# A change to a kernel

A Trainium2 kernel in raw Bass. Each change is traced through the code before it is run; then its result is given, and at the end why.

## The inputs

From the reference program:

~~~python
kernel_name = 'mk_seq_preln_d1_jaxref_r8_18ed53'
~~~

The reference program's inputs, by name, type and shape:

~~~text
L0_attn_x: float32 [4, 512, 128]
L0_attn_W_kqv: float32 [128, 384]
L0_attn_m: float32 [16, 1, 1]
L0_ffn_Wqkv: float32 [6, 128, 3072]
L0_ffn_q_scale: float32 [6, 64]
L0_ffn_k_scale: float32 [6, 64]
L0_ffn_Wo: float32 [6, 1024, 128]
L0_ffn_ln_g: float32 [6, 128]
L0_ffn_ln_b: float32 [6, 128]
L0_ffn_W1: float32 [6, 128, 682]
L0_ffn_b1: float32 [6, 682]
L0_ffn_W2: float32 [6, 341, 128]
L0_ffn_b2: float32 [6, 128]
~~~

## The kernel

This version passes the check below. Parts that the changes do not touch are left out, as marked.

~~~python
from contextlib import ExitStack
import numpy as np
import concourse.bass as bass
from concourse import mybir
F32 = mybir.dt.float32
F32R = mybir.dt.float32r
BF16 = mybir.dt.bfloat16
ALU = mybir.AluOpType
ACT = mybir.ActivationFunctionType
AX_X = mybir.AxisListType.X
P = 128
SEQS, TOK, D = 4, 512, 128
CHUNKS = TOK // P
HEADS = 16
GLOBAL_DIM = D // HEADS
GROUP = 4
SLOT = P // GROUP
MAX_ROW = 3 * GLOBAL_DIM + 4
GROUPS = SEQS * GROUP
STEPS = 2 * CHUNKS
WARM_BURST = 10
WARM_STEP = 1
DEPTH = 6
DIM_HEAD = 64
# ... lines 25 to 31 stand in the diff
NF = len(FFN_TILES)
BODIES = DEPTH * SEQS
HALVES = 2 * BODIES
LN_EPS = 1e-5
MASKED = -1e30
# ... lines 37 to 39 left out
MAX_ROWS = 64
def rotary_constants():
# ... lines 42 to 48 left out
    scale = base[None, :] ** power[:, None]
    scale = np.concatenate([scale, scale], -1).astype(np.float32)
# ... lines 51 to 57 left out
    return np.stack([np.concatenate([x.T, x.T], 0) for x in tables], 1).astype(np.float32)
def shape_constants():
    i = np.arange(P)[:, None]
    causal = np.where(np.arange(P)[None, :] <= i, 0.0, MASKED)
    part = np.arange(P)
    key = np.arange(2 * WINDOW)[None, None, :]
# ... lines 64 to 83 stand in the diff
    blocks = np.concatenate(strips, 1).astype(np.float32)
    eye = np.eye(P, dtype=np.float32)
# ... lines 86 to 93 stand in the diff
    low_q = ((row >= n) & (row < 2 * n)).astype(np.float32)
    low_k = ((row >= 2 * n) & (row < 3 * n)).astype(np.float32)
    real = (row < 3 * n).astype(np.float32)
# ... lines 97 to 107 left out
LOW_Q, LOW_K, SIGN_Q, SIGN_K, M_HI_Q, M_LO_Q, M_HI_K, M_LO_K, C_EPS, C_TINY, C_SHIFT, C_ZERO = range(12)
def build_program(nc, x, w_kqv, m, w_qkv, q_scale, k_scale, w_o, ln_g, ln_b, w_1, b_1, w_2, b_2,
                  rotary, masks, blocks, wide, out):
    with ExitStack() as ctx:
        def sb(name, shape, dt=F32):
            return ctx.enter_context(nc.sbuf_tensor(name, shape, dt))
        def sem(name):
            return ctx.enter_context(nc.semaphore(name))
# ... lines 116 to 132 stand in the diff
            return wide_sb[0:rows, SQUARES + 2 * TOK + i:SQUARES + 2 * TOK + i + 1]
        zero = const(C_ZERO)
        tab_sb = sb("tab_sb", [P, 2 * 4 * TOK])
        scales = sb("scales", [P, 2, DEPTH])
        vecs = sb("vecs", [P, 3, DEPTH])
        b1_sb = sb("b1_sb", [P, 2 * NF, DEPTH])
# ... lines 139 to 178 stand in the diff
        wk_pad = o_feat[:, 1, :]
        add_q = o_feat[:, 2:2 + GROUP, :]
# ... lines 181 to 185 left out
        m_cols = sq_flat[:, 16:16 + 4 * GROUP]
# ... lines 187 to 198 stand in the diff
        o_group = inv_flat[:, 3 * TOK:4 * TOK]
        pt_glob = rot[:].rearrange("p a g i t -> p (a g i t)")[:, 0:3 * GROUP * TOK].rearrange(
            "p (i r q) -> p i r q", i=3, r=GROUP)
# ... lines 202 to 208 stand in the diff
        blocks_sb = blocks_flat.rearrange("p (a b c) -> p a b c", a=3, b=GROUP)
# ... lines 210 to 212 left out
        s_zero = sem("zeroed")
# ... lines 214 to 220 stand in the diff
        p_w1 = sem("pool_w1")
# ... lines 222 to 256 left out
        s_xr = sem("x_shift_loaded")
        s_xc = sem("x_shift_high")
        s_xs = sem("xs_ready")
# ... lines 260 to 266 left out
        s_ln = sem("norm_ln")
        s_r = sem("rnorm")
        s_rd = sem("rnorm_stored")
        s_rb = sem("rnorm_spread")
# ... lines 271 to 277 stand in the diff
        s_nm = sem("max_rows_ready")
        s_st = sem("turned_scores")
        s_e = sem("probs_ready")
        s_sm = sem("sums_ready")
        s_lns = sem("sums_ln")
# ... lines 283 to 288 stand in the diff
        f_wo = sem("f_wo")
# ... lines 290 to 304 left out
        f_x = sem("f_x")
# ... lines 306 to 308 left out
        O_BANK, TURN_BANK = bank[6], bank[7]
# ... lines 310 to 318 left out
        PLACE = {step: at for at, step in enumerate(RING)}
# ... lines 320 to 331 left out
        TURNS = turn_order()
        NORMS = [x for x in TURNS if x[0] in "xy"]
        def ring_pair(phase, g, i):
            return ring[PLACE[phase, g, i] % 3]
        F_BANK, N_BANK = bank[6], bank[7]
# ... lines 337 to 344 stand in the diff
            sp.dma_start(x_tok[:], x.rearrange("b (c p) d -> p (b c) d", p=P)).then_inc(s_x, 16)
            sp.dma_start(wide_sb[:], wide).then_inc(s_const, 16)
            sp.dma_start(mask_raw, masks).then_inc(s_const, 16)
# ... lines 348 to 350 left out
            with nc.allow_non_contiguous_dma("sixteen numbers"):
                for r in range(3 * GLOBAL_DIM, 3 * GLOBAL_DIM + 4):
                    sp.dma_start(m_col[r:r + SLOT * (GROUP - 1) + 1:SLOT, :],
# ... lines 354 to 365 stand in the diff
            def load_wo(l):
                sp.dma_start(wo_sb[:], w_o[l, :, :].rearrange("(a p) n -> p a n", p=P)).then_inc(s_wo, 16)
            def load_w1(l, par):
                sp.dma_start(tab_sb[:, par * 4 * TOK:par * 4 * TOK + 2 * FFN], w_1[l, :, :]).then_inc(s_w1, 16)
            def load_w2(l):
                sp.dma_start(w2_sb[:, 0:NF - 1, :], w_2[l, 0:(NF - 1) * P, :].rearrange("(a p) n -> p a n", p=P)
# ... lines 372 to 384 stand in the diff
                    sp.wait_ge(s_rot, m)
                for a in range(2):
                    sp.dma_start(t_sin[a:P - 1 + a:2, :, :], sin_raw[1 - a:P - a:2, :, :]).then_inc(s_swap, 16)
            def store_norms(c, k):
# ... lines 389 to 391 left out
                sp.dma_start(r_rows[k, :, :], r_norm[0:P:SLOT // 2, :]).then_inc(s_rd, 16)
            def spread_norms(c, k):
                if some(c):
                    sp.wait_ge(s_fin, c)
                sp.wait_ge(s_rd, 16 * (c + 1))
# ... lines 397 to 414 stand in the diff
                for a in range(2):
                    n = 2 * g + a
                    nxt = not (last and s == SEQS - 1 and a == 1)
# ... lines 418 to 423 stand in the diff
                            spread_inverses(n - 1, 1 - a)
                        if i == 2 and nxt:
                            spread_norms(2 * n + 2, 0)
# ... lines 427 to 435 stand in the diff
                            sp.wait_ge(f_wo, SEQS * l)
# ... lines 437 to 443 left out
                        if s == 1 and not last and a == 1 and i == 2:
                            sp.wait_ge(s_w1s, l + 1)
                            load_tables(l + 1, 1 - par)
# ... lines 447 to 459 stand in the diff
                load_pair(0, pair)
            with nc.allow_non_contiguous_dma("per-feature parameters, once"):
                for i, src in enumerate((q_scale, k_scale)):
                    cols = src.rearrange("l d -> d l")
                    for h in range(2):
                        base = h * DIM_HEAD
                        for a in range(2):
                            sp.dma_start(scales[base + a:base + DIM_HEAD - 1 + a:2, i, :],
                                         cols[a * DIM_HEAD // 2:(a + 1) * DIM_HEAD // 2, :]).then_inc(s_par, 16)
# ... lines 469 to 478 left out
            sp.dma_start(x_rows, x_flat).then_inc(s_xst, 16)
# ... lines 480 to 489 left out
            for l in range(1, DEPTH - 1):
# ... lines 491 to 497 stand in the diff
                    i = s * CHUNKS + c
                    sp.wait_ge(o_e, i + 1)
                    sp.dma_start(out[s, c * P:(c + 1) * P, :], x_out[:, i, :]).then_inc(s_out, 16)
            sp.wait_ge(s_out, 16 * SEQS * CHUNKS)
# ... lines 502 to 504 left out
        def _(pool):
            pool.memset(m_col[:], 0.0).then_inc(s_zero, 1)
# ... lines 507 to 523 stand in the diff
                dst = rot[:, par, i, :, :]
                pool.tensor_tensor(dst, dst, t_sin[:], ALU.add).then_inc(s_rot, 1)
            def scale_out(n, g, a):
# ... lines 527 to 540 stand in the diff
            def split_w1(l, par):
                pool.wait_ge(s_w1, 16 * (l + 1))
                if some(l):
                    pool.wait_ge(f_h, 2 * NF * SEQS * l)
                raw = tab_sb[:, par * 4 * TOK:par * 4 * TOK + 2 * FFN]
                pool.tensor_tensor(w1_hi[:], raw, zero.to_broadcast([P, 2 * FFN]), ALU.add).then_inc(p_w1, 1)
                pool.wait_ge(p_w1, l + 1)
                pool.tensor_tensor(w1_lo[:], raw, w1_hi[:].bitcast(F32), ALU.subtract).then_inc(s_w1s, 1)
            def scale_tables(l, par):
                pool.wait_ge(s_traw, 16 * (l + 1))
                tables = tab_sb[:, par * 4 * TOK:(par + 1) * 4 * TOK].rearrange("p (i t) -> p i t", i=4)
                for k in range(2):
                    one = pool.tensor_tensor(tables[:, k:4:2, :], tables[:, k:4:2, :],
                                             scales[:, k, bass.ds(l, 1)].unsqueeze(2).to_broadcast([P, 2, TOK]), ALU.mult)
                one.then_inc(s_tab, 1)
            def body(l, s, par, first, last):
                g = SEQS * l + s
                for a in range(2):
                    n = 2 * g + a
                    nxt = not (last and s == SEQS - 1 and a == 1)
                    for i in range(4):
                        if nxt:
# ... lines 563 to 568 stand in the diff
                        if a == 0 and not (last and s == SEQS - 1):
# ... lines 570 to 576 left out
            def split_group(g, k):
                j = 2 * g + k
                pool.wait_ge(a_hi, j + 1)
                pool.tensor_tensor(part_hi[:], part_hi[:], (add_q, add_k)[k][:, g % GROUP, :], ALU.add).then_inc(a_mix, 1)
# ... lines 581 to 603 left out
        def _(pe):
            def three(dst, lhs, rhs, stop=True):
                (lh, ll), (rh, rl) = lhs, rhs
                pe.matmul(dst, lh, rh, start=True, stop=False)
                pe.matmul(dst, lh, rl, start=False, stop=False)
                return pe.matmul(dst, ll, rh, start=False, stop=True)
# ... lines 610 to 753 left out
            def project(g, a, par, i):
# ... lines 755 to 762 left out
                for k in range(2):
                    mm = three(bank[k][:], (w_hi[:, k, pair, :], w_lo[:, k, pair, :]), xs)
                mm.then_inc(s_p, 1)
            def norm2(n, c):
                pe.wait_ge(s_sq, 4 * n + 2 * c + 2)
                if c == 0:
                    pe.wait_ge(s_ve, 4 * n + 2)
                else:
                    pe.wait_ge(s_ve, 4 * n + 4)
                for t in range(4):
                    mm = pe.matmul(N_BANK[SLOT * t:SLOT * (t + 1), :], in_head, sq[:, t // 2, t % 2, :],
                                   start=True, stop=True)
                mm.then_inc(s_n2, 1)
# ... lines 776 to 786 stand in the diff
                    if some(n):
                        pe.wait_ge(s_nm, n)
# ... lines 789 to 801 stand in the diff
                if some(n):
                    pe.wait_ge(s_oe, 2 * n - 1 + u)
                dst = ring[1 + u]
# ... lines 805 to 807 left out
                for pair in range(2):
                    for i in range(CHUNKS):
                        for c in range(4):
                            for h in range(2):
                                rows = slice(DIM_HEAD * h, DIM_HEAD * (h + 1))
                                w = 4 * i + c
                                skip = WINDOW if w == 0 else 0
                                at = pair * 2 * P + i * 2 * WINDOW
                                q0, k0 = 2 * WINDOW * w + 1, 2 * WINDOW * (w - 1) + 1 + 2 * skip
                                mm = pe.matmul(dst[SLOT * c:SLOT * (c + 1), h, at + skip:at + 2 * WINDOW],
# ... lines 818 to 820 left out
                mm.then_inc(s_s, 1)
            def turn_max(n, last):
                pe.wait_ge(s_mx, 2 * n + 2)
# ... lines 824 to 877 stand in the diff
                    def run():
                        if half == 0:
                            pe.wait_ge(s_nrm, 4 * (f + 1))
# ... lines 881 to 886 stand in the diff
                            mm.then_inc(f_wo, 1)
                    return run
                def mean():
# ... lines 890 to 894 left out
                def up(i):
                    def run():
                        at, n = FFN_TILES[i % NF]
                        off = at + (FFN if i < NF else 0)
                        if i == 0:
                            pe.wait_ge(f_ylo, f + 1)
# ... lines 901 to 906 stand in the diff
                def down():
                    pe.wait_ge(f_he, 2 * NF * (f + 1))
                    pe.wait_ge(s_w2, 32 * (l + 1))
                    for j, (_, n) in enumerate(FFN_TILES):
                        mm = pe.matmul(F_BANK[:], w2_sb[0:n, j, :], gates[0:n, j, :], start=(j == 0),
                                       stop=(j == NF - 1))
                    mm.then_inc(f_w2, 1)
# ... lines 914 to 917 left out
            def body(g, par, new=True, old=True, last=False):
                mine = ffn_parts(g - 1) if new else {}
                late = ffn_parts(g - 2) if old else {}
                for a in range(2):
# ... lines 922 to 948 left out
                    turned_scores(n, a, 0)
                    if a == 0:
                        late.get("down", nothing)()
# ... lines 952 to 957 stand in the diff
                        mine.get("wo0", nothing)()
                    else:
                        mine.get("g0", nothing)()
# ... lines 961 to 972 stand in the diff
# ... lines 973 to 1004 left out
        def _(act):
# ... lines 1006 to 1080 left out
            def squares(n, i):
# ... lines 1082 to 1085 left out
                act.activation(sq[:, i % 2, :, :], ring[0][:], ACT.Square).then_inc(s_sq, 1)
            def rnorm(c):
# ... lines 1088 to 1090 left out
                act.activation(r_norm[:], N_BANK[:], ACT.Ln, bias=const(C_TINY), scale=float(2 ** NORM_SHIFT)
                               ).then_inc(s_ln, 1)
                act.wait_ge(s_ln, c + 1)
                act.activation(r_norm[:], r_norm[:], ACT.Exp, bias=const(C_SHIFT), scale=-0.5).then_inc(s_r, 1)
            def value_out(n, a, t):
                act.wait_ge(s_v, 4 * n + t + 1)
                if t == 0 and some(n - 1):
                    act.wait_ge(s_o, n - 1)
                act.activation(v_sb[:, a, t * TOK:(t + 1) * TOK], N_BANK[:], ACT.Copy).then_inc(s_ve, 1)
# ... lines 1100 to 1120 stand in the diff
                    act.wait_ge(f_cen, f + 1)
                    act.activation(sq_f, x_cen, ACT.Square).then_inc(f_sq, 1)
                def rstd_f_():
                    act.wait_ge(f_var, f + 1)
                    act.activation(rstd_f, F_BANK[:], ACT.Ln, bias=const(C_EPS)).then_inc(f_ln, 1)
                    act.wait_ge(f_ln, f + 1)
                    act.activation(rstd_f, rstd_f, ACT.Exp, scale=-0.5).then_inc(f_rstd, 1)
# ... lines 1128 to 1149 left out
            def body(g, new=True, old=True, first=False, last=False):
                mine = ffn_parts(g - 1) if new else {}
                late = ffn_parts(g - 2) if old else {}
                for a in range(2):
# ... lines 1154 to 1179 left out
                    exps(n, 0)
                    if not end:
# ... lines 1182 to 1193 stand in the diff
                squares(0, i)
# ... lines 1195 to 1210 left out
        def _(dve):
# ... lines 1212 to 1323 left out
            def rope(g, a, i):
# ... lines 1325 to 1332 left out
                at = (l % 2) * 4 * TOK
                both = ring[0][:].rearrange("p a t -> p (a t)")
# ... lines 1335 to 1341 stand in the diff
                dve.wait_ge(s_rb, 32 * (2 * n + c + 1))
                dve.wait_ge(s_rot, 4 * n + 2 * c + 2)
                dst = rot[:, a, 2 * c:2 * c + 2, :, :].rearrange("p g i t -> p (g i) t")
# ... lines 1345 to 1427 left out
                        mine.get("mid", nothing)()
# ... lines 1429 to 1435 stand in the diff
            body(0, new=False, old=False)
            body(1, old=False)
            for g in range(2, BODIES - 1):
# ... lines 1439 to 1468 left out
~~~

## The check

Each version is built for the chip and then run in the instruction-level simulator with its race detector on. The run must end, and the outputs must be finite and agree with the reference within bounds. A version can fail by a data race, a semaphore race, a deadlock, NaN or inf, wrong values, a read of memory that it has not written, or a refusal by the build. The simulator fills memory that was never written with NaN and refuses most reads of bytes that still belong to an earlier tile.

## Change 1, to the kernel above

~~~diff
--- before.py
+++ after.py
@@ -25,7 +25,9 @@
 INNER = HEADS * DIM_HEAD
 PAIRS = INNER // P
 WINDOW = 32
-BLOCKS = TOK // WINDOW
+KEYS = 64
+SPAN = KEYS + WINDOW
+STRIPS = TOK // P
 QK_SCALE = 8.0
 FFN = int(D * 4 * 2 / 3)
 FFN_TILES = [(j * P, min(P, FFN - j * P)) for j in range(-(-FFN // P))]
@@ -64,20 +66,15 @@
     query = (part % WINDOW)[:, None, None]
     window = (4 * np.arange(CHUNKS)[None, :, None] + (part // WINDOW)[:, None, None])
     by_query = np.where((key >= query) & (key <= query + WINDOW) & ((window > 0) | (key >= WINDOW)), 0.0, MASKED)
-    token = np.arange(TOK)[None, :]
-    own = np.arange(WINDOW)[:, None]
-    by_key = np.zeros((P, TOK))
-    for e in range(2):
-        ahead = (token - WINDOW * e) % (2 * WINDOW) - own
-        by_key[WINDOW * e:WINDOW * (e + 1)] = np.where((ahead >= 0) & (ahead <= WINDOW) & (token >= WINDOW * e),
-                                                       0.0, MASKED)
-    pick = np.zeros((P, 2, 2, P))
-    for e in range(2):
-        for h in range(2):
-            for k in range(WINDOW):
-                pick[WINDOW * e + k, e, h, k::WINDOW] = 1.0
-            for pair in range(GROUP):
-                pick[MAX_ROWS + 4 * (pair // 2) + 2 * h + pair % 2, e, h, WINDOW * pair:WINDOW * (pair + 1)] = 1.0
+    ahead = np.arange(SPAN)[None, :] - np.arange(KEYS)[:, None]
+    by_key = np.zeros((P, STRIPS, SPAN))
+    by_key[0:KEYS] = np.where((ahead >= 0) & (ahead <= WINDOW), 0.0, MASKED)[:, None, :]
+    by_key = by_key.reshape(P, -1)
+    pick = np.zeros((P, 8, P))
+    for head in range(8):
+        for c in range(2):
+            pick[np.arange(KEYS), head, KEYS * c + np.arange(KEYS)] = 1.0
+            pick[MAX_ROWS + SLOT * c + head, head, KEYS * c:KEYS * (c + 1)] = 1.0
     masks = np.concatenate([by_query.reshape(P, -1), np.eye(P), by_key, pick.reshape(P, -1)], 1).astype(np.float32)
     strips = [np.tile(a.reshape(GROUP, SLOT, P).transpose(1, 0, 2).reshape(SLOT, -1), (GROUP, 1))
               for a in (np.eye(P), causal, causal.T)]
@@ -86,8 +83,8 @@
     mean = np.full((P, P), 1.0 / D, np.float32)
     col = np.arange(SLOT)[None, :]
     in_head = (part[:, None] // DIM_HEAD == col // (SLOT // 2)).astype(np.float32)
-    in_pair = (part[:, None] // SLOT == col // (SLOT // GROUP)).astype(np.float32)
-    squares = np.concatenate([eye, mean, in_head, in_pair], 1)
+    in_part = [np.repeat(part[:, None] // KEYS == c, SLOT, 1).astype(np.float32) for c in range(2)]
+    squares = np.concatenate([eye, mean, in_head] + in_part, 1)
     row = np.arange(P) % SLOT
     n = GLOBAL_DIM
     pos = np.arange(TOK, dtype=np.float32)[None, :]
@@ -116,17 +113,18 @@
         ring = [ctx.enter_context(nc.psum_tensor(f"ring{i}", [P, 2, 512], F32)) for i in range(3)]
         bank = [ring[i // 2][:, i % 2, :] for i in range(6)]
         bank += [ctx.enter_context(nc.psum_tensor(f"bank{i}", [P, 512], F32))[:, :] for i in (6, 7)]
-        MASKS = 2 * P + P + TOK + 4 * P
+        MASKS = 2 * P + P + STRIPS * SPAN + 8 * P
         mask_sb = sb("mask_sb", [P, MASKS], BF16)
         query_mask = mask_sb[:, 0:2 * P]
         eye16 = mask_sb[:, 2 * P:3 * P]
-        warm16 = key_rows = mask_sb[:, 3 * P:3 * P + TOK]
-        pick = [[mask_sb[0:MAX_ROWS + 8, 3 * P + TOK + (2 * e + h) * P:3 * P + TOK + (2 * e + h + 1) * P]
-                 for h in range(2)] for e in range(2)]
-        SQUARES = 2 * P + 2 * SLOT
+        warm16 = mask_sb[:, 3 * P:3 * P + TOK]
+        key_rows = mask_sb[:, 3 * P:3 * P + STRIPS * SPAN]
+        MAX_END = MAX_ROWS + SLOT + 8
+        pick = [mask_sb[0:MAX_END, 3 * P + STRIPS * SPAN + i * P:3 * P + STRIPS * SPAN + (i + 1) * P] for i in range(8)]
+        SQUARES = 2 * P + 3 * SLOT
         wide_sb = sb("wide_sb", [P, SQUARES + 2 * TOK + 12])
         eye, mean_w = (wide_sb[:, i * P:(i + 1) * P] for i in range(2))
-        in_head, in_pair = (wide_sb[:, 2 * P + i * SLOT:2 * P + (i + 1) * SLOT] for i in range(2))
+        in_head, in_low, in_high = (wide_sb[:, 2 * P + i * SLOT:2 * P + (i + 1) * SLOT] for i in range(3))
         q_pos = wide_sb[:, SQUARES:SQUARES + TOK]
         k_pos = wide_sb[:, SQUARES + TOK:SQUARES + 2 * TOK]
         def const(i, rows=P):
@@ -139,40 +137,36 @@
         m_col = sb("m_col", [P, GROUP])
         x_tok = sb("x_tok", [P, SEQS * CHUNKS, D])
         state = sb("state", [P, SEQS * TOK])
-        w_hi = sb("w_hi", [P, 2, PAIRS, P], F32R)
-        w_lo = sb("w_lo", [P, 2, PAIRS, P], F32R)
-        wv_sb = sb("wv_sb", [P, PAIRS, P])
-        w_raw = sb("w_raw", [P, 2, 2, P])
+        w_hi = sb("w_hi", [P, 3, PAIRS, P], F32R)
+        w_lo = sb("w_lo", [P, 3, PAIRS, P], F32R)
+        w_raw = sb("w_raw", [P, 2, 3, P])
         wo_sb = sb("wo_sb", [P, PAIRS, D])
         w1_hi = sb("w1_hi", [P, 2 * FFN], F32R)
         w1_lo = sb("w1_lo", [P, 2 * FFN], F32R)
         w2_sb = sb("w2_sb", [P, NF, D])
         xs_parts = sb("xs_parts", [P, 4, TOK], F32R)
         x_flat = x_tok[:].rearrange("p c d -> p (c d)")
-        x_shift = x_flat[:, 0:2 * TOK].rearrange("p (a t) -> p a t", a=2)
+        x_shift, r_norm, inv_sums, x_mid = (x_flat[:, i * TOK:(i + 1) * TOK] for i in range(4))
         v_sb = sb("v_sb", [P, 2, GROUP * TOK])
         sq = sb("sq", [P, 2, 2, TOK])
         sin_raw = sb("sin_raw", [P, 2, TOK])
-        raw = [sin_raw[:], x_flat[:, 2 * TOK:4 * TOK].rearrange("p (a t) -> p a t", a=2)]
         t_sin = sb("t_sin", [P, 2, TOK])
         rot = sb("rot", [P, 2, GROUP, 2, TOK])
         x_out = rot[:].rearrange("p a g i t -> p (a g i t)")[:, 0:SEQS * TOK].rearrange("p (c d) -> p c d", d=D)
         rot16 = rot[:].bitcast(BF16)
-        probs = sb("probs", [P, 2, 2, TOK])
+        probs = sb("probs", [P, 2, GROUP, STRIPS * SPAN])
         r_all = sb("r_all", [P, 4, TOK])
-        r_norm = sb("r_norm", [P, TOK])
         neg_max = sb("neg_max", [P, 2 * 4 * CHUNKS], BF16)
-        inv_all = sb("inv_all", [P, 2, GROUP, TOK // 2])
-        inv_sums = sb("inv_sums", [P, TOK // 2])
+        inv_all = sb("inv_all", [P, GROUP, TOK])
         o_feat = sb("o_feat", [P, PAIRS, TOK])
         gates = sb("gates", [P, NF, TOK])
-        x_mid = sb("x_mid", [P, TOK])
         y_parts = sb("y_parts", [P, 2, TOK], F32R)
         y_hi, y_lo = y_parts[:, 0, :], y_parts[:, 1, :]
         x_sh = gates[:, 0, :]
         sq_f = y_f = gates[:, 1, :]
         rstd_f, x_cen = q_pos, k_pos
-        mask_raw = gates[:].rearrange("p a t -> p (a t)")[:, 0:MASKS]
+        rot_flat = rot[:].rearrange("p a g i t -> p (a g i t)")
+        mask_raw = rot_flat[:, 12 * TOK:12 * TOK + MASKS]
         blocks_raw = state[:, 0:3 * TOK]
         wkqv_sb = sin_raw[:, 0, 0:3 * P]
         wq_pad = o_feat[:, 0, :]
@@ -187,12 +181,12 @@
         stats = sq_flat[:, TOK:TOK + CHUNKS * 6].rearrange("p (c k) -> p c k", k=6)
         mean_var = sq_flat[:, 2 * TOK:2 * TOK + CHUNKS * 2].rearrange("p (c k) -> p c k", k=2)
         rstd = sq_flat[:, 3 * TOK:3 * TOK + CHUNKS]
-        x_nrm = x_mid[:, :].rearrange("p (c d) -> p c d", c=CHUNKS)
-        probs_flat = probs[:].rearrange("p a b t -> p (a b) t")
+        x_nrm = rot_flat[:, 15 * TOK:16 * TOK].rearrange("p (c d) -> p c d", c=CHUNKS)
+        probs_flat = probs[:].rearrange("p a b t -> p (a b t)")[:, 0:4 * TOK].rearrange("p (a t) -> p a t", a=4)
         xn_t = [probs_flat[:, 0, :], probs_flat[:, 1, :]]
         part_hi = probs_flat[:, 2, :]
         scaled = probs_flat[:, 3, :]
-        inv_flat = inv_all[:].rearrange("p a b t -> p (a b t)")
+        inv_flat = inv_all[:].rearrange("p a t -> p (a t)")
         v_slots = [[o_feat[:, 6, :], o_feat[:, 7, :], gates[:, 0, :], gates[:, 1, :]],
                    [t_sin[:, 0, :], t_sin[:, 1, :], gates[:, 2, :], inv_flat[:, 0:TOK]]]
         row_max = inv_flat[:, TOK:3 * TOK].rearrange("p (b c k) -> p b c k", b=2, c=CHUNKS)
@@ -202,7 +196,7 @@
         ka = [w1_hi[:, 0:TOK], w1_lo[:, 0:TOK], y_hi, y_lo]
         x_rows = nc.dram_tensor("x_rows", (P, SEQS * TOK), F32, kind="Internal").ap()
         r_rows = nc.dram_tensor("r_rows", (2, 8, TOK), F32, kind="Internal").ap()
-        inv_rows = nc.dram_tensor("inv_rows", (2, 2 * 8, TOK // 2), F32, kind="Internal").ap()
+        inv_rows = nc.dram_tensor("inv_rows", (2, 8, TOK), F32, kind="Internal").ap()
         g_inv = sb("g_inv", [P, CHUNKS, GROUP])
         o_glob = v_sb[:, 0, 0:TOK].rearrange("p (c d) -> p c d", c=CHUNKS)
         blocks_flat = v_sb[:, 1, 0:3 * GROUP * P // 2].bitcast(BF16)
@@ -214,7 +208,6 @@
         s_x = sem("x_loaded")
         s_raw = [sem(f"qk_raw{i}_loaded") for i in range(2)]
         s_w = sem("qk_split")
-        s_wv = sem("v_weights_loaded")
         s_xst = sem("x_stored")
         s_xre = sem("x_reloaded")
         p_hi = sem("pool_hi")
@@ -271,7 +264,6 @@
         s_fin = sem("qk_final")
         s_v = sem("v_projected")
         s_ve = sem("v_out")
-        s_cp = sem("qk_out")
         s_s = sem("rounded_scores")
         s_mx = sem("max_ready")
         s_tm = sem("max_turned")
@@ -283,6 +275,7 @@
         s_inv = sem("sums_inverted")
         s_id = sem("inverses_stored")
         s_ib = sem("inverses_spread")
+        s_at = sem("attended_first_turn")
         s_o = sem("attended")
         s_oe = sem("attended_out")
         s_nrm = sem("o_feat_ready")
@@ -337,8 +330,8 @@
         HALF = D // 2
         def some(value):
             return not (isinstance(value, int) and value <= 0)
-        def queries(j, e):
-            return min(2 * WINDOW, TOK - WINDOW * j)
+        def queries(b):
+            return min(SPAN, TOK - KEYS * b)
         block = ctx.enter_context(nc.Block())
         @block.sync
         def _(sp):
@@ -354,12 +347,8 @@
                                  m.rearrange("(g h) a b -> h (g a b)", g=GROUP)).then_inc(s_const, 16)
             def load_pair(l, pair):
                 sp.dma_start(w_raw[:, pair % 2, :, :],
-                             w_qkv[l, :, :].rearrange("d (t n) -> d t n", t=3)[:, 0:2, pair * P:(pair + 1) * P]
+                             w_qkv[l, :, :].rearrange("d (t n) -> d t n", t=3)[:, :, pair * P:(pair + 1) * P]
                              ).then_inc(s_raw[pair % 2], 16)
-            def load_values(l, a):
-                at = 2 * INNER + a * INNER // 2
-                sp.dma_start(wv_sb[:, 4 * a:4 * a + 4, :],
-                             w_qkv[l, :, at:at + INNER // 2].rearrange("d (p n) -> d p n", p=4)).then_inc(s_wv, 16)
             def load_tables(l, par):
                 sp.dma_start(tab_sb[:, par * 4 * TOK:(par + 1) * 4 * TOK], rotary.rearrange("p i t -> p (i t)")
                              ).then_inc(s_traw, 16)
@@ -372,13 +361,12 @@
                              ).then_inc(s_w2, 16)
                 sp.dma_start(w2_sb[0:FFN_TILES[-1][1], NF - 1, :], w_2[l, (NF - 1) * P:FFN, :]).then_inc(s_w2, 16)
             def shifted_input(g, s):
-                if some(g - 1):
-                    sp.wait_ge(s_v, PAIRS * (g - 1))
-                    sp.wait_ge(s_xs, g - 1)
+                if some(g):
+                    sp.wait_ge(s_xs, g)
                 sp.wait_ge(f_x, 1 if g < SEQS else g - 2)
                 at = s * TOK
-                sp.dma_start(x_shift[0:HALF, s % 2, :], state[0:HALF, at:at + TOK]).then_inc(s_xr, 16)
-                sp.dma_start(x_shift[HALF:P, s % 2, 1:TOK], state[HALF:P, at:at + TOK - 1]).then_inc(s_xr, 16)
+                sp.dma_start(x_shift[0:HALF, :], state[0:HALF, at:at + TOK]).then_inc(s_xr, 16)
+                sp.dma_start(x_shift[HALF:P, 1:TOK], state[HALF:P, at:at + TOK - 1]).then_inc(s_xr, 16)
             def swap_halves(m):
                 sp.wait_ge(s_sin, m + 1)
                 if some(m):
@@ -397,18 +385,18 @@
                 for h in range(2):
                     sp.dma_start(r_all[DIM_HEAD * h:DIM_HEAD * (h + 1), :, :],
                                  r_rows[k, h:8:2, :].partition_broadcast(DIM_HEAD)).then_inc(s_rb, 16)
-            def store_inverses(n, a):
-                sp.wait_ge(s_inv, n + 1)
-                if some(n - 1):
+            def store_inverses(n, a, u):
+                sp.wait_ge(s_inv, 2 * n + u + 1)
+                if u == 0 and some(n - 1):
                     sp.wait_ge(s_ib, 32 * (n - 1))
-                sp.dma_start(inv_rows[a, :, :], inv_sums[0:P:8, :]).then_inc(s_id, 16)
+                sp.dma_start(inv_rows[a, 4 * u:4 * u + 4, :], inv_sums[0:P:SLOT, :]).then_inc(s_id, 16)
             def spread_inverses(n, a):
                 if some(n):
                     sp.wait_ge(s_nrm, 2 * n)
-                sp.wait_ge(s_id, 16 * (n + 1))
+                sp.wait_ge(s_id, 32 * (n + 1))
                 for h in range(2):
-                    sp.dma_start(inv_all[DIM_HEAD * h:DIM_HEAD * (h + 1), :, :, :].rearrange("p a b t -> p (a b) t"),
-                                 inv_rows[a, 8 * h:8 * h + 8, :].partition_broadcast(DIM_HEAD)).then_inc(s_ib, 16)
+                    sp.dma_start(inv_all[DIM_HEAD * h:DIM_HEAD * (h + 1), :, :],
+                                 inv_rows[a, h:8:2, :].partition_broadcast(DIM_HEAD)).then_inc(s_ib, 16)
             def body(l, s, par, first, last):
                 g = SEQS * l + s
                 l_next = l + 1 if s == SEQS - 1 and not last else None
@@ -418,6 +406,8 @@
                     for i in range(4):
                         if i == 2 and nxt:
                             store_norms(2 * n + 2, 0)
+                        if i == 3:
+                            store_inverses(n, a, 0)
                         if nxt:
                             swap_halves(4 * n + 4 + i)
                         if i == 0 and not (first and s == 0 and a == 0):
@@ -427,9 +417,6 @@
                         if a == 0 and i == 2 and not (last and s == SEQS - 1):
                             shifted_input(g + 1, (s + 1) % SEQS)
                         if l_next is not None:
-                            if i == 0:
-                                sp.wait_ge(s_v, 8 * SEQS * l + 28 + 4 * a)
-                                load_values(l_next, a)
                             sp.wait_ge(s_w, PAIRS * l_next + 4 * a + i - 1)
                             load_pair(l_next, 4 * a + i)
                         if s == 0 and not first and a == 1 and i == 0:
@@ -447,13 +434,11 @@
                     if nxt:
                         store_norms(2 * n + 3, 1)
                         spread_norms(2 * n + 3, 1)
-                    store_inverses(n, a)
+                    store_inverses(n, a, 1)
             def layer(l, par, first=False, last=False):
                 for s in range(SEQS):
                     body(l, s, par, first, last)
             load_tables(0, 0)
-            load_values(0, 0)
-            load_values(0, 1)
             for pair in range(PAIRS):
                 if pair >= 2:
                     sp.wait_ge(s_w, pair - 1)
@@ -491,7 +476,7 @@
                 layer(l, l % 2)
             layer(DEPTH - 1, 1, last=True)
             spread_inverses(HALVES - 1, 1)
-            sp.wait_ge(s_st, 2 * HALVES)
+            sp.wait_ge(s_st, 4 * HALVES)
             sp.dma_start(x_out.rearrange("p c d -> p (c d)"), x_rows).then_inc(s_xre, 16)
             for s in range(SEQS):
                 for c in range(CHUNKS):
@@ -507,17 +492,18 @@
             def split_pair(l, pair):
                 pool.wait_ge(s_raw[pair % 2], 16 * (PAIRS // 2 * l + pair // 2 + 1))
                 hi, lo = w_hi[:, :, pair, :], w_lo[:, :, pair, :]
-                raw = w_raw[:, pair % 2, :, :].rearrange("p t (h a j) -> p t h a j", h=2, a=2)
-                hi, lo = (part.rearrange("p t (h j a) -> p t h a j", h=2, a=2) for part in (hi, lo))
+                raw = w_raw[:, pair % 2, :, :]
+                halves = raw[:, 0:2, :].rearrange("p t (h a j) -> p t h a j", h=2, a=2)
+                hi2, lo2 = (part[:, 0:2, :].rearrange("p t (h j a) -> p t h a j", h=2, a=2) for part in (hi, lo))
                 for a in range(2):
-                    one = pool.tensor_tensor(hi[:, :, :, a, :], raw[:, :, :, a, :],
-                                             zero.unsqueeze(2).unsqueeze(3).to_broadcast([P, 2, 2, DIM_HEAD // 2]), ALU.add)
-                one.then_inc(p_hi, 1)
+                    pool.tensor_tensor(hi2[:, :, :, a, :], halves[:, :, :, a, :],
+                                       zero.unsqueeze(2).unsqueeze(3).to_broadcast([P, 2, 2, DIM_HEAD // 2]), ALU.add)
+                pool.tensor_tensor(hi[:, 2, :], raw[:, 2, :], zero.to_broadcast([P, P]), ALU.add).then_inc(p_hi, 1)
                 pool.wait_ge(p_hi, PAIRS * l + pair + 1)
                 for a in range(2):
-                    one = pool.tensor_tensor(lo[:, :, :, a, :], raw[:, :, :, a, :], hi[:, :, :, a, :].bitcast(F32),
-                                             ALU.subtract)
-                one.then_inc(s_w, 1)
+                    pool.tensor_tensor(lo2[:, :, :, a, :], halves[:, :, :, a, :], hi2[:, :, :, a, :].bitcast(F32),
+                                       ALU.subtract)
+                pool.tensor_tensor(lo[:, 2, :], raw[:, 2, :], hi[:, 2, :].bitcast(F32), ALU.subtract).then_inc(s_w, 1)
             def add(m, par, i):
                 pool.wait_ge(s_cos, m + 1)
                 pool.wait_ge(s_swap, 32 * (m + 1))
@@ -527,14 +513,14 @@
                 pool.wait_ge(s_ib, 32 * (n + 1))
                 pool.wait_ge(s_oe, 2 * n + 2)
                 for u in range(2):
-                    dst = o_feat[:, 4 * a + 2 * u:4 * a + 2 * u + 2, :].rearrange("p g (q t) -> p g q t", q=2)
-                    pool.tensor_tensor(dst, dst, inv_all[:, :, 2 * u:2 * u + 2, :].rearrange("p q g t -> p g q t"),
-                                       ALU.mult).then_inc(s_nrm, 1)
+                    dst = o_feat[:, 4 * a + 2 * u:4 * a + 2 * u + 2, :]
+                    pool.tensor_tensor(dst, dst, inv_all[:, 2 * u:2 * u + 2, :], ALU.mult).then_inc(s_nrm, 1)
             def shifted_parts(g, s):
-                raw, hi, lo = x_shift[:, s % 2, :], xs_parts[:, 2 * (s % 2), :], xs_parts[:, 2 * (s % 2) + 1, :]
+                raw, hi, lo = x_shift, xs_parts[:, 2 * (s % 2), :], xs_parts[:, 2 * (s % 2) + 1, :]
                 pool.wait_ge(s_xr, 32 * (g + 1))
                 if some(g - 1):
                     pool.wait_ge(s_p, PAIRS * (g - 1))
+                    pool.wait_ge(s_v, PAIRS * (g - 1))
                 pool.tensor_tensor(hi, raw, zero.to_broadcast([P, TOK]), ALU.add).then_inc(s_xc, 1)
                 pool.wait_ge(s_xc, g + 1)
                 pool.tensor_tensor(lo, raw, hi.bitcast(F32), ALU.subtract).then_inc(s_xs, 1)
@@ -563,6 +549,7 @@
                             add(4 * n + 4 + i, 1 - a, i)
                         if s == SEQS - 1 and not last:
                             pool.wait_ge(s_p, PAIRS * g + 4 * a + i + 1)
+                            pool.wait_ge(s_v, 4 * (n + 1))
                             split_pair(l + 1, 4 * a + i)
                         if i == 1 and not (first and s == 0 and a == 0):
                             scale_out(n - 1, g, 1 - a)
@@ -776,11 +763,11 @@
             def value_tile(g, a, par, t):
                 n = 2 * g + a
                 if t == 0:
-                    pe.wait_ge(s_wv, 16 * (2 * (g // SEQS) + a + 1))
+                    pe.wait_ge(s_w, PAIRS * (g // SEQS) + 4 * a + 4)
                     if isinstance(n, int) and n == 1:
                         pe.wait_ge(s_ln, 2)
                     elif some(n - 1):
-                        pe.wait_ge(s_lns, n - 1)
+                        pe.wait_ge(s_lns, 2 * n - 2)
                 elif t == 1:
                     pe.wait_ge(s_ve, 4 * n + 1)
                 elif t == 2:
@@ -789,13 +776,13 @@
                     else:
                         pe.wait_ge(s_ln, 1)
                 else:
-                    pe.wait_ge(s_ve, 4 * n + 3)
-                for j in range(4):
-                    for pair in range(GROUP):
-                        at = WINDOW * (4 * t + j)
-                        mm = pe.matmul(N_BANK[SLOT * pair:SLOT * (pair + 1), j * P:(j + 1) * P],
-                                       x_shift[:, par, at:at + WINDOW], wv_sb[:, 4 * a + pair, :], start=True, stop=True)
-                mm.then_inc(s_v, 1)
+                    if some(n):
+                        pe.wait_ge(s_lns, 2 * n - 1)
+                    else:
+                        pe.wait_ge(s_ve, 3)
+                rows = slice(t * P, (t + 1) * P)
+                three(N_BANK[:], (xs_parts[:, 2 * par, rows], xs_parts[:, 2 * par + 1, rows]),
+                      (w_hi[:, 2, 4 * a:4 * a + 4, :], w_lo[:, 2, 4 * a:4 * a + 4, :])).then_inc(s_v, 1)
             def max_scores(n, a, u):
                 if u == 0:
                     pe.wait_ge(s_fin, 2 * n + 2)
@@ -824,54 +811,74 @@
                 if not last:
                     pe.wait_ge(s_ln, 2 * n + 3)
                 else:
-                    pe.wait_ge(s_lns, n)
+                    pe.wait_ge(s_lns, 2 * n)
                 for i in range(CHUNKS):
                     mm = pe.matmul(N_BANK[MAX_ROWS:MAX_ROWS + 8, i * P:(i + 1) * P],
                                    neg_max[:, i:i + 29:CHUNKS], eye16, start=True, stop=True)
                 mm.then_inc(s_tm, 1)
-            def turned_scores(n, a, e):
-                if e == 0:
+            def turned_scores(n, a, u):
+                if u == 0:
                     pe.wait_ge(s_nm, n + 1)
-                dst = ring[1 + e]
-                for h in range(2):
-                    pe.matmul(dst[:, h, :], pick[e][h], key_rows[0:MAX_ROWS + 8, :], start=True, stop=False,
+                else:
+                    pe.wait_ge(s_e, 4 * n + 2)
+                for pair in range(2):
+                    dst = ring[1 + pair]
+                    for h in range(2):
+                        pe.matmul(dst[:, h, 0:STRIPS * SPAN], pick[4 * u + 2 * h + pair], key_rows[0:MAX_END, :],
+                                  start=True, stop=False, skip_group_check=True)
+                    for k in range(STRIPS):
+                        for c in range(2):
+                            at = KEYS * (2 * k + c)
+                            wide_ = queries(2 * k + c)
+                            for h in range(2):
+                                rows = slice(DIM_HEAD * h, DIM_HEAD * (h + 1))
+                                mm = pe.matmul(dst[KEYS * c:KEYS * (c + 1), h, SPAN * k:SPAN * k + wide_],
+                                               rot[rows, a, 2 * u + pair, 1, at:at + KEYS],
+                                               rot[rows, a, 2 * u + pair, 0, at:at + wide_],
+                                               start=False, stop=(k == STRIPS - 1), skip_group_check=True)
+                    mm.then_inc(s_st, 1)
+            def sum_probs(n, u, last):
+                pe.wait_ge(s_e, 4 * n + 2 * u + 2)
+                if u == 0:
+                    if not last:
+                        pe.wait_ge(s_ve, 4 * n + 7)
+                    else:
+                        pe.wait_ge(s_nm, n + 1)
+                else:
+                    pe.wait_ge(s_ve, 4 * (n + 1))
+                    if not last:
+                        pe.wait_ge(s_ln, 2 * n + 4)
+                    else:
+                        pe.wait_ge(s_lns, 2 * n + 1)
+                strips = probs[:, u, :, :].rearrange("p i (k s) -> p i k s", s=SPAN)
+                for i in range(GROUP):
+                    dst = N_BANK[SLOT * i:SLOT * (i + 1), :].rearrange("p (k s) -> p k s", s=P)
+                    pe.matmul(dst[:, :, 0:SPAN], in_low, strips[:, i, :, :], start=True, stop=False,
                               skip_group_check=True)
-                for j in range(e, BLOCKS, 2):
-                    at, wide_ = WINDOW * j, queries(j, e)
-                    for pair in range(GROUP):
-                        for h in range(2):
-                            rows = slice(DIM_HEAD * h, DIM_HEAD * (h + 1))
-                            mm = pe.matmul(dst[SLOT * pair:SLOT * (pair + 1), h, at:at + wide_],
-                                           rot[rows, a, pair, 1, at:at + WINDOW], rot[rows, a, pair, 0, at:at + wide_],
-                                           start=False, stop=(j + 2 >= BLOCKS), skip_group_check=True)
-                mm.then_inc(s_st, 1)
-            def sum_probs(n, last):
-                pe.wait_ge(s_e, 2 * n + 2)
-                if not last:
-                    pe.wait_ge(s_ln, 2 * n + 4)
-                else:
-                    pe.wait_ge(s_nm, n + 1)
-                for e in range(2):
-                    for t in range(4):
-                        q = (t % 2) * TOK // 2
-                        mm = pe.matmul(N_BANK[SLOT * t:SLOT * (t + 1), 0:TOK // 2], in_pair,
-                                       probs[:, e, t // 2, q:q + TOK // 2], start=(e == 0), stop=(e == 1))
+                for i in range(GROUP):
+                    dst = N_BANK[SLOT * i:SLOT * (i + 1), :].rearrange("p (k s) -> p k s", s=P)
+                    pe.matmul(dst[:, :, KEYS:P], in_high, strips[:, i, :, 0:KEYS], start=False, stop=False,
+                              skip_group_check=True)
+                for i in range(GROUP):
+                    dst = N_BANK[SLOT * i:SLOT * (i + 1), :].rearrange("p (k s) -> p k s", s=P)
+                    mm = pe.matmul(dst[:, 1:STRIPS, 0:WINDOW], in_high, strips[:, i, 0:STRIPS - 1, KEYS:SPAN],
+                                   start=False, stop=True, skip_group_check=True)
                 mm.then_inc(s_sm, 1)
-            def attend_local(n, a, e):
-                if e == 0:
-                    pe.wait_ge(s_ve, 4 * (n + 1))
-                for j in range(e, BLOCKS, 2):
-                    at, wide_ = WINDOW * j, queries(j, e)
-                    for pair in range(GROUP):
-                        for h in range(2):
-                            keys = slice(SLOT * pair, SLOT * (pair + 1))
-                            col = P * j + DIM_HEAD * h
-                            mm = pe.matmul(bank[2 + pair][DIM_HEAD * h:DIM_HEAD * (h + 1), at:at + wide_],
-                                           v_sb[keys, a, col:col + DIM_HEAD], probs[keys, e, h, at:at + wide_],
-                                           start=(e == 0 and j == 0), stop=(e == 1 and j == BLOCKS - 1),
-                                           skip_group_check=True)
-                if e == 1:
-                    mm.then_inc(s_o, 1)
+            def attend_local(n, a, turn):
+                for u in range(2):
+                    for k in range(STRIPS):
+                        for c in range(2):
+                            pair = c if turn == 0 else 1 - c
+                            at, wide_ = KEYS * (2 * k + c), queries(2 * k + c)
+                            keys = slice(KEYS * c, KEYS * (c + 1))
+                            for h in range(2):
+                                col = TOK * k + P * (2 * u + pair) + DIM_HEAD * h
+                                mm = pe.matmul(ring[1 + u][DIM_HEAD * h:DIM_HEAD * (h + 1), pair, at:at + wide_],
+                                               v_sb[keys, a, col:col + DIM_HEAD],
+                                               probs[keys, u, 2 * pair + h, SPAN * k:SPAN * k + wide_],
+                                               start=(turn == 0 and k == 0), stop=(turn == 1 and k == STRIPS - 1),
+                                               skip_group_check=True)
+                mm.then_inc(s_at if turn == 0 else s_o, 1)
             def ffn_parts(f):
                 l = f // SEQS
                 def out_proj(half):
@@ -881,6 +888,8 @@
                             pe.wait_ge(s_wo, 16 * (l + 1))
                             pe.wait_ge(f_x, f + 1)
                         for a in range(4 * half, 4 * half + 4):
+                            if a == PAIRS - 1 and not (isinstance(f, int) and f == BODIES - 1):
+                                pe.wait_ge(s_at, 2 * f + 3)
                             mm = pe.matmul(F_BANK[:], wo_sb[:, a, :], o_feat[:, a, :], start=(a == 0),
                                            stop=(a == PAIRS - 1), skip_group_check=True)
                         if half == 1:
@@ -901,6 +910,8 @@
                             pe.wait_ge(s_w1s, l + 1)
                         else:
                             pe.wait_ge(f_he, 2 * NF * f + i)
+                        if i == 1 and not (isinstance(f, int) and f == BODIES - 1):
+                            pe.wait_ge(s_at, 2 * f + 4)
                         three(F_BANK[0:n, :], (w1_hi[:, off:off + n], w1_lo[:, off:off + n]), (y_hi, y_lo)
                               ).then_inc(f_h, 1)
                     return run
@@ -952,6 +963,7 @@
                     if not end:
                         value_tile(gn, an, parn, 2)
                     turned_scores(n, a, 1)
+                    sum_probs(n, 0, end)
                     if not end:
                         project(gn, an, parn, 3)
                     if a == 0:
@@ -961,12 +973,14 @@
                     if not end:
                         value_tile(gn, an, parn, 3)
                         norm2(n + 1, 1)
-                    sum_probs(n, end)
+                    sum_probs(n, 1, end)
                     attend_local(n, a, 0)
                     if a == 0:
                         mine.get("wo1", nothing)()
                     else:
                         mine.get("g1", nothing)()
+                    if not new:
+                        pe.wait_ge(s_at, n + 1)
                     attend_local(n, a, 1)
                     if a == 1:
                         mine.get("g2", nothing)()
@@ -1100,21 +1114,27 @@
             def max_rows(n):
                 act.wait_ge(s_tm, n + 1)
                 if some(n):
-                    act.wait_ge(s_st, 2 * n)
-                act.activation(key_rows[MAX_ROWS:MAX_ROWS + 8, :], N_BANK[MAX_ROWS:MAX_ROWS + 8, :], ACT.Copy
-                               ).then_inc(s_nm, 1)
-            def exps(n, e):
-                act.wait_ge(s_st, 2 * n + e + 1)
-                if e == 0 and some(n):
-                    act.wait_ge(s_o, n)
-                act.activation(probs[:, e, :, :], ring[1 + e][:], ACT.Exp).then_inc(s_e, 1)
-            def invert_sums(n):
-                act.wait_ge(s_sm, n + 1)
-                if some(n):
-                    act.wait_ge(s_id, 16 * n)
-                act.activation(inv_sums[:], N_BANK[:, 0:TOK // 2], ACT.Ln).then_inc(s_lns, 1)
-                act.wait_ge(s_lns, n + 1)
-                act.activation(inv_sums[:], inv_sums[:], ACT.Exp, scale=-1.0).then_inc(s_inv, 1)
+                    act.wait_ge(s_st, 4 * n)
+                turned = N_BANK[MAX_ROWS:MAX_ROWS + 8, :].rearrange("p (k s) -> p k s", s=P)
+                low = key_rows[MAX_ROWS:MAX_ROWS + 8, :].rearrange("p (k s) -> p k s", s=SPAN)
+                high = key_rows[MAX_ROWS + SLOT:MAX_END, :].rearrange("p (k s) -> p k s", s=SPAN)
+                act.activation(low, turned[:, :, 0:SPAN], ACT.Copy)
+                act.activation(high[:, :, 0:KEYS], turned[:, :, KEYS:P], ACT.Copy)
+                act.activation(high[:, 0:STRIPS - 1, KEYS:SPAN], turned[:, 1:STRIPS, 0:WINDOW], ACT.Copy).then_inc(s_nm, 1)
+            def exps(n, u):
+                for pair in range(2):
+                    act.wait_ge(s_st, 4 * n + 2 * u + pair + 1)
+                    if u == 0 and pair == 0 and some(n):
+                        act.wait_ge(s_o, n)
+                    act.activation(probs[:, u, 2 * pair:2 * pair + 2, :], ring[1 + pair][:, :, 0:STRIPS * SPAN], ACT.Exp
+                                   ).then_inc(s_e, 1)
+            def invert_sums(n, u):
+                act.wait_ge(s_sm, 2 * n + u + 1)
+                if some(2 * n + u):
+                    act.wait_ge(s_id, 16 * (2 * n + u))
+                act.activation(inv_sums, N_BANK[:], ACT.Ln).then_inc(s_lns, 1)
+                act.wait_ge(s_lns, 2 * n + u + 1)
+                act.activation(inv_sums, inv_sums, ACT.Exp, scale=-1.0).then_inc(s_inv, 1)
             def ffn_parts(f):
                 l = f // SEQS
                 def square_f():
@@ -1182,12 +1202,13 @@
                         value_out(n + 1, 1 - a, 2)
                         squares(n + 1, 3)
                     exps(n, 1)
+                    invert_sums(n, 0)
                     if a == 1:
                         mine.get("g0", nothing)()
                     if not end:
                         value_out(n + 1, 1 - a, 3)
                         rnorm(2 * n + 3)
-                    invert_sums(n)
+                    invert_sums(n, 1)
                     if a == 1:
                         mine.get("g1", nothing)()
             for i in range(4):
@@ -1335,7 +1356,7 @@
                 dve.tensor_tensor(sin_raw[:].rearrange("p a t -> p (a t)"), both,
                                   tab_sb[:, at + 2 * TOK:at + 4 * TOK], ALU.mult).then_inc(s_sin, 1)
                 if i == 0 and some(n - 1):
-                    dve.wait_ge(s_st, 2 * n - 2)
+                    dve.wait_ge(s_st, 4 * n - 4)
                 dve.tensor_tensor(rot[:, a, i, :, :].rearrange("p a t -> p (a t)"), both,
                                   tab_sb[:, at:at + 2 * TOK], ALU.mult).then_inc(s_cos, 1)
             def final(n, a, c):
@@ -1429,7 +1450,7 @@
             dve.wait_ge(s_par, 16 * PARAM_LOADS)
             dve.wait_ge(a_state, SEQS)
             dve.wait_ge(s_xst, 16)
-            dve.memset(x_shift[HALF:P, :, 0:1], 0.0).then_inc(f_x, 1)
+            dve.memset(x_shift[HALF:P, 0:1], 0.0).then_inc(f_x, 1)
             for i in range(4):
                 rope(0, 0, i)
             final(0, 0, 0)
~~~

### Trace

1. The hunks, in order.
 - Constants: `KEYS=64`, `SPAN=96`, `STRIPS=4`. `by_key` and `pick` are reshaped, and `in_pair` becomes `in_low`/`in_high`.
 - `mask_sb` is 1792 wide and `SQUARES` is 352.
 - SBUF: `w_hi`, `w_lo` and `w_raw` gain a value slice, `wv_sb` goes, `probs` grows. `x_shift` becomes a single slot of `x_flat`, and `r_norm`, `inv_sums` and `x_mid` move into `x_flat`. `mask_raw` and `x_nrm` move into `rot`.
 - DRAM `inv_rows` becomes (2,8,512). `s_wv` and `s_cp` go; `s_at` is added.
 - SP: loads of three slices, a single `x_shift`, inverses stored in two halves.
 - Pool: `split_pair`, `scale_out`, waits on `s_v`.
 - PE: `value_tile`, `turned_scores`, `sum_probs`, `attend_local`, waits on `s_at`.
 - Act: `max_rows`, `exps`, `invert_sums`. DVE: `s_st` becomes `4*n-4`, and the memset changes.

2. Space in bytes per partition. mask 3584, wide 5552, tab 16384, small parameters 280, m_round 16, x_tok 8192, state 8192, w_hi+w_lo 24576, w_raw 3072, wo 4096, w1 5456, w2 1536, xs 8192, v 16384, sq 8192, sin_raw+t_sin 8192, rot 32768, probs 12288, r_all 8192, neg_max 64, inv_all 8192, o_feat 16384, gates 6144, y 4096, g_inv 64. The sum is 210088 against about 208 KiB usable by the Trainium skill's SBUF page. About 2.7 KB is left, so the named tensors fit.

3. Do the aliases in `x_flat` touch the stored input? `x_rows` is stored with `s_xst`. DVE waits `s_xst` 16 before the memset that gives `f_x` 1, and `shifted_input(0)` waits `f_x` 1. Projections, norms, `r_norm` and `inv_sums` all descend from that load. Closed. `x_shift` is single: load g waits `s_xs >= g`, which the low subtract of g-1 raises after a wait on the high part. Column 0 of `x_shift[HALF:P]` is never rewritten.

4. `mask_raw` takes `rot_flat` 6144..7935, and `x_nrm` takes 7680..8191: 256 columns shared. `pt_glob` ends at 6144, so it is clear. The overlap is safe only if the mask is converted before the first normalised row is written. Both lines are left out; nothing printed shows a violation.

5. Value weights. `load_pair` brings t=0..2, and `split_pair` writes slice 2 unpermuted, as the old direct load did. `p_hi` is on the last of three ordered Pool writes, and each core reads back its own partitions. `value_tile` for m waits `s_w >= 8*layer+4a+4`, four pairs of that half. The overwrite at s=3 waits `s_v >= 4(n+1)`, the last tile of n, which PE made a step earlier. For `xs_parts`, slot g reuses g-2, and both `s_p` and `s_v` reach 8(g-1). Moving width is 4*128=512, one bank. Closed without a cycle.

6. N_BANK in step n, with m=n+1. Tile 0 waits `s_lns 2m-2` (all sums through n-1). Tile 1 waits `s_ve 4m+1`. `turn_max` waits the first rnorm of m. `sum_probs(n,0)` waits `s_ve 4n+7`, three tiles of m evacuated. Tile 3 waits `s_lns 2m-1=2n+1`, the first sums read. `norm2(m,1)` waits `s_ve 4m+4`. `sum_probs(n,1)` waits `s_ln 2n+4`. At the end, `s_nm n+1` and `s_lns 2n+1` replace these. Each write follows the preceding read.

7. Does Act's order hang? Act does exps(n,0), value_out 2, squares 3, exps(n,1), invert 0. PE does turned_scores(n,1) on `s_e 4n+2`, then sums 0 on value_out 2, then project 3. Squares 3 then exps then invert 0 proceed. SP blocks at i=3 on `s_inv 2n+1` before swap 4n+7; project 3 needs ropes through i=2, whose swaps SP issues earlier. No cycle appears.

8. Scores. `pick` writes 128 partitions by 384 with start; strips then add at partitions 64c, rows 64h, bank h, so one 64-row tile per bank. Head index 4u+2h+pair equals the old order. `max_rows` puts tokens 128k+s in row 64+head for low. For high, tokens 128k+64+s go to row 96+head. Block 7 has width min(96,512-448)=64; columns 64..95 of the last high strip keep the loaded zeros, so exp gives 0 or 1 and no product gives it a nonzero weight. Rows 72..95 are loaded zeros. `max_rows` waits `s_st 4n`, four increments per step.

9. Sums. `in_low` starts each quadrant at columns 0..95 of each 128. The high part adds at 64..95 and overwrites at 96..127, where bits are clear by the PSUM page's `has_written` rule. The tail adds to 0..31 of strips 1..3. Every column is covered.

10. Attention. Turn 0 has pair=c, so row tile c writes bank c; turn 1 swaps them. The Trainium skill's PSUM page forbids different row tiles in one bank at once, so the turns need a completion wait or an explicit drain. `wo1` for f=g-1 waits `s_at 2f+3=2g+1`, the a=0 turn. `up(1)` waits 2f+4=2g+2, the a=1 turn. Without new parts, `pe.wait_ge(s_at, n+1)` stands between. Is `up(1)` in `g1` and not earlier? Its grouping is left out; if it sat in `g0`, PE would wait on its own later turn. The values match a place in `g1`, between the turns.

11. Attention arithmetic: start occurs once per bank and half (k=0, turn 0). Pair 0 gets 0..95 from c=0, then 64..159 from c=1, adding on 64..95 and overwriting 96..127. V column 512k+128(2u+pair)+64h matches value tile t=k. `probs` index 2pair+h matches `exps`. Banks 2+2u+pair are unchanged for the evacuation, and `sum_probs(n,1)` waits `s_e 4n+4` before attention overwrites the scores.

12. Inverses. Row 4u+2pair+h is stored from every 32nd partition; spread takes h:8:2, giving pair order 2u+pair. Invert waits `s_id 16(2n+u)`, so one store is in flight. `inv_rows[a]` reuse waits `s_ib 32(n-1)`. DVE's `4*n-4` covers the readers of n-2.

13. Weighing: no printed line yields a fault. The riskiest new access is the two-turn attention into shared banks, closed by the `s_at` waits. The remaining exposure is the `x_nrm`/`mask_raw` overlap and the grouping of `up(1)`. The forecast is a pass.

Verdict before the run: it passes the check (chance of passing: 75 in 100).

### Result

The version passed the check. It also gave the right result on a Trainium2 chip.

## Why change 1 passed

A near version failed with a data race:

~~~text
PsumBankConflict: PSUM bank conflict (core 0): PE WRITE(ring1) and the earlier PE WRITE(ring1) both use PSUM bank 3, partitions 0-31, and nothing orders them: the earlier instruction is PE instruction #3423 and engine PE is only synchronized with PE instructions through #3396. PSUM collision: two Tensor Engine matmuls from different row tiles (stationary operands at SBUF partitions 64 and 0, tiling mode 64x64) write the same PSUM bank quadrant (partitions 0-63 and 0-63) without ordering. The PE array runs different row tiles of one tiling mode concurrently; on trn2 this is NRT error 1004 (PSUM_COLLISION) at 4 or more fp32 columns per matmul and silently wrong sums at 1-2 columns.
[cut]
~~~

From that version to this one:

~~~diff
--- before.py
+++ after.py
@@ -276,4 +276,5 @@
         s_id = sem("inverses_stored")
         s_ib = sem("inverses_spread")
+        s_at = sem("attended_first_turn")
         s_o = sem("attended")
         s_oe = sem("attended_out")
@@ -845,4 +846,5 @@
                         pe.wait_ge(s_nm, n + 1)
                 else:
+                    pe.wait_ge(s_ve, 4 * (n + 1))
                     if not last:
                         pe.wait_ge(s_ln, 2 * n + 4)
@@ -864,6 +866,4 @@
                 mm.then_inc(s_sm, 1)
             def attend_local(n, a, turn):
-                if turn == 0:
-                    pe.wait_ge(s_ve, 4 * (n + 1))
                 for u in range(2):
                     for k in range(STRIPS):
@@ -879,6 +879,5 @@
                                                start=(turn == 0 and k == 0), stop=(turn == 1 and k == STRIPS - 1),
                                                skip_group_check=True)
-                if turn == 1:
-                    mm.then_inc(s_o, 1)
+                mm.then_inc(s_at if turn == 0 else s_o, 1)
             def ffn_parts(f):
                 l = f // SEQS
@@ -890,4 +889,6 @@
                             pe.wait_ge(f_x, f + 1)
                         for a in range(4 * half, 4 * half + 4):
+                            if a == PAIRS - 1 and not (isinstance(f, int) and f == BODIES - 1):
+                                pe.wait_ge(s_at, 2 * f + 3)
                             mm = pe.matmul(F_BANK[:], wo_sb[:, a, :], o_feat[:, a, :], start=(a == 0),
                                            stop=(a == PAIRS - 1), skip_group_check=True)
@@ -910,4 +911,6 @@
                         else:
                             pe.wait_ge(f_he, 2 * NF * f + i)
+                        if i == 1 and not (isinstance(f, int) and f == BODIES - 1):
+                            pe.wait_ge(s_at, 2 * f + 4)
                         three(F_BANK[0:n, :], (w1_hi[:, off:off + n], w1_lo[:, off:off + n]), (y_hi, y_lo)
                               ).then_inc(f_h, 1)
@@ -977,4 +980,6 @@
                     else:
                         mine.get("g1", nothing)()
+                    if not new:
+                        pe.wait_ge(s_at, n + 1)
                     attend_local(n, a, 1)
                     if a == 1:
~~~

The riskiest place is `attend_local`. In one turn, rows 0-63 (c=0) write one bank of `ring[1 + u]` and rows 64-127 (c=1) the other; `pair = c if turn == 0 else 1 - c` swaps the banks in the next turn. So each bank is written by both row tiles, and the second must not start while the first is in flight. The PSUM page states the rule: different row tiles may not access one bank at the same time, and software must order them.

The order comes from `mm.then_inc(s_at if turn == 0 else s_o, 1)` on turn 0's last matmul and from a PE wait before turn 1: `pe.wait_ge(s_at, 2 * f + 3)` in `out_proj` for a=0, `pe.wait_ge(s_at, 2 * f + 4)` in `up(1)` for a=1, and `pe.wait_ge(s_at, n + 1)` where `new` is false. With f=g-1 the first two are 2g+1 and 2g+2, which is n+1 for each half.

The near version had none of these. Its message names PE writes to `ring1`, bank 3, from stationary operands at partitions 64 and 0; the earlier one is PE instruction #3423, and PE is synchronized only through #3396. The message names no source line, but `attend_local` writes bank 3 (`pair` 1 of `ring[1]`) from partitions 64-127 in turn 0 and from 0-63 in turn 1, and the version that orders these two turns passed.

The trace in hindsight. Step 10 decided it: it found the shared banks, the PSUM rule and the three waits, with the right counts. The near version's message confirms that the waits are needed.

Step 2's sum recounts to 210088 bytes, step 6's thresholds agree with the code, and step 11's probs and V indices match.

Step 4 left the `x_nrm`/`mask_raw` overlap open, with both accesses in left-out lines; the pass settles it for this version. Step 10 left the grouping of `up(1)` open; the finished run excludes the hang feared there, and the absence of a conflict fits a place in `g1`.

To carry over. When a change makes matmuls of two row tiles of one tiling mode write the same PSUM bank quadrant in successive passes, check that before the second pass there is a PE wait that shows the first pass's last matmul complete (here a semaphore on that matmul and a PE wait on it) or an explicit drain, on every path, those without the interleaved work included.
